# A change to a kernel

A Trainium2 kernel in Tile. Each change is traced through the code before it is run; then its result is given, and at the end why.

## The inputs

From the reference program:

~~~python
kernel_name = 'mk_adj_preln_d2_adj_512_c6f238'
~~~

The reference program's inputs, by name, type and shape:

~~~text
x: float32 [64, 256, 512]
adj: bool [64, 256, 256]
L0_gnn_map_w: float32 [512, 512]
L0_gnn_map_b: float32 [512]
L0_gnn_q_w: float32 [512, 512]
L0_gnn_q_b: float32 [512]
L0_gnn_k_w: float32 [512, 512]
L0_gnn_k_b: float32 [512]
L0_gnn_gcn_map_w: float32 [512, 512]
L0_gnn_gcn_map_b: float32 [512]
L0_gnn_gcn_W: float32 [64, 64]
L1_gnn_Wq: float32 [512, 256]
L1_gnn_Wk: float32 [512, 256]
L1_gnn_Wv: float32 [512, 256]
L1_gnn_Wo: float32 [256, 512]
L1_gnn_bo: float32 [512]
~~~

## The kernel

This version passes the check below. Parts that the changes do not touch are left out, as marked.

~~~python
from contextlib import ExitStack
import concourse.bass as bass
import concourse.tile as tile
from concourse import mybir
from concourse.masks import make_identity
from concourse._compat import with_exitstack
F32 = mybir.dt.float32
BF16 = mybir.dt.bfloat16
I32 = mybir.dt.int32
U8 = mybir.dt.uint8
U16 = mybir.dt.uint16
AF = mybir.ActivationFunctionType
ALU = mybir.AluOpType
AX = mybir.AxisListType
BIG = 2.0 ** 100
LN_EPS = 1e-5
COS_EPS = 1e-8
THRESHOLD = 0.1
SUM_MAX = 2.0 ** 60
class Weights:
    BLOCKS = ((0, 0), (1, 0), (1, 1), (0, 1))
    def __init__(self, nc, const, a):
        P, D, DH = 128, a["x"].shape[2], 64
        self.nc, self.const, self.a = nc, const, a
        self.ident = const.tile([P, P], F32, name="ident")
        make_identity(nc, self.ident)
        self.gb = const.tile([P, D // P], F32, name="gb")
        nc.gpsimd.dma_start(out=self.gb, in_=a["gcn_map_b"].rearrange("(c p) -> p c", p=P))
        self.below = const.tile([P, 1], F32, name="below")
        nc.vector.memset(self.below, -THRESHOLD)
        self.ones = const.tile([P, DH], F32, name="ones")
        nc.vector.memset(self.ones, 1.0)
        self.blk32 = const.tile([P, 32], F32, name="blk32")
# ... lines 34 to 36 left out
        self.two = const.tile([P, 2, 32], F32, name="two")
# ... lines 38 to 40 left out
        self.wc = const.tile([P, 7, D // P // 2, D // 2], F32, name="wc")
        self.bc = const.tile([P, D], F32, name="bc")
    def load_w(self, key, name):
        ap = self.a[key]
        t = self.const.tile([128, ap.shape[0] // 128, ap.shape[1]], F32, name=name)
        self.nc.sync.dma_start(out=t, in_=ap.rearrange("(c p) f -> p c f", p=128))
        return t
    def load_seven(self, keys, name, queues=1):
        aps = [self.a[k] for k in (keys if isinstance(keys, tuple) else (keys, keys))]
        half = aps[0].shape[0] // 2
        width = aps[0].shape[1] if isinstance(keys, tuple) else aps[0].shape[1] // 2
        t = self.const.tile([128, 7, half // 128, width], F32, name=name)
        for n, (i, j) in enumerate(self.BLOCKS):
            f = 0 if isinstance(keys, tuple) else j * width
            block = aps[j][i * half:(i + 1) * half, f:f + width]
            queue = (self.nc.sync, self.nc.scalar)[n % queues]
            queue.dma_start(out=t[:, n], in_=block.rearrange("(c p) f -> p c f", p=128))
        return t
    def finish_seven(self, t):
        sub = self.nc.vector.tensor_sub
        sub(t[:, 5], t[:, 2], t[:, 3])
        sub(t[:, 3], t[:, 3], t[:, 0])
        sub(t[:, 4], t[:, 2], t[:, 3])
        sub(t[:, 6], t[:, 1], t[:, 4])
    def load_b(self, key, name):
        ap = self.a[key]
        t = self.const.tile([128, ap.shape[0] // 128], F32, name=name)
        self.nc.gpsimd.dma_start(out=t, in_=ap.rearrange("(c p) -> p c", p=128))
        return t
    def load_map(self):
        self.wm, self.bm = self.load_seven("map_wT", "wm", 2), self.load_b("map_b", "bm")
    def load_scores(self):
        self.wq, self.bq = self.load_seven("q_wT", "wq"), self.load_b("q_b", "bq")
        self.wk, self.bk = self.load_seven("k_wT", "wk"), self.load_b("k_b", "bk")
    def load_rest(self):
        self.wv1 = self.load_seven("Wv", "wv1")
        self.wqk1 = self.load_seven(("Wq", "Wk"), "wqk1")
        self.wo1 = self.load_w("Wo", "wo1")
        bo = self.a["bo"]
        self.bo_b = self.const.tile([128, bo.shape[0]], F32, name="bo_b")
        self.nc.sync.dma_start(out=self.bo_b, in_=bass.AP(tensor=bo.tensor, offset=bo.offset,
                                                            ap=[[0, 128], [1, bo.shape[0]]]))
    def load_folded(self, gws):
        gw = self.a["gcn_map_w"].rearrange("(c p) f -> p c f", p=128)
        for k, t in enumerate(gws):
            self.nc.sync.dma_start(out=t, in_=gw[:, 2 * k:2 * k + 2, :])
    def load_twice(self, gt):
        self.nc.vector.memset(gt, 0.0)
        for j in range(2):
            self.nc.gpsimd.dma_start(out=gt[j * 64:(j + 1) * 64, j * 64:(j + 1) * 64], in_=self.a["gcn_WT"])
    def fold(self, gws, gt, bank, put, cs):
        nc, P = self.nc, 128
        NKC = self.gb.shape[1]
        for c in cs:
            p = bank(f"p_wc{c}", [P, NKC * P])
            for k in range(NKC):
                nc.tensor.matmul(p[:, k * P:(k + 1) * P], gws[k // 2][:, k % 2, c * P:(c + 1) * P], gt,
                                 start=True, stop=True)
            put(c, p)
    def spread_bias(self, gbb):
        self.nc.vector.tensor_copy(gbb, self.gb[:, :, None].to_broadcast([128, self.gb.shape[1], 128]))
    def fold_bias(self, gbb, gt, bank):
        nc, P = self.nc, 128
        NKC = self.gb.shape[1]
        p = bank("p_bc", [P, NKC * P])
        for k in range(NKC):
            nc.tensor.matmul(p[:, k * P:(k + 1) * P], gbb[:, k, :], gt, start=True, stop=True)
        nc.scalar.copy(self.bc, p)
    def put_seven(self, c, p):
        i, k = divmod(c, self.wc.shape[2])
        half = self.wc.shape[3]
        for j in range(2):
            self.nc.scalar.copy(self.wc[:, self.BLOCKS.index((i, j)), k, :], p[:, j * half:(j + 1) * half])
@with_exitstack
def fast_path(ctx, tc, a, w, chk, out):
    nc = tc.nc
    x, adj = a["x"], a["adj"]
    B, S, D = x.shape
    P, DH = 128, 64
    H0, NKC = D // DH, D // P
    INNER = a["Wq"].shape[1]
    H1, NIC = INNER // DH, INNER // P
    NT = S // P
    SCALE = DH ** -0.5
    io = ctx.enter_context(tc.tile_pool(name="io", bufs=4))
    sb2 = ctx.enter_context(tc.tile_pool(name="sb2", bufs=2))
    sb1 = ctx.enter_context(tc.tile_pool(name="sb1", bufs=1))
    small = ctx.enter_context(tc.tile_pool(name="small", bufs=4))
    dram = ctx.enter_context(tc.tile_pool(name="dram", bufs=2, space=bass.MemoryType.DRAM))
    ring = ctx.enter_context(tc.tile_pool(name="ring", bufs=8, space=bass.MemoryType.PSUM))
# ... lines 131 to 133 left out
    def bank(name, shape=(P, 2, S), dtype=F32):
        return ring.tile(list(shape), dtype, tag="bank", name=name)
    class Graph:
        pass
    def load(i):
        g = Graph()
        g.i, g.e, g.d, g.far = i, {}, {}, {}
        g.xs = io.tile([P, NT, D], F32, tag="xs", name=f"xs{i}")
        nc.sync.dma_start(out=g.xs, in_=x_t[i])
        g.ad = io.tile([P, NT, S], U8, tag="ad", name=f"ad{i}", bufs=3)
        nc.sync.dma_start(out=g.ad, in_=adj_t[i])
        return g
    def moments(g, tag):
        st = small.tile([P, NT, 6], F32, tag="st", name=f"st{tag}", bufs=2)
        g.mv = small.tile([P, NT, 2], F32, tag="mv", name=f"mv{tag}")
        for t in range(NT):
            nc.vector.bn_stats(st[:, t, :], g.xs[:, t, :])
            nc.vector.bn_aggr(g.mv[:, t, :], st[:, t, :])
        g.rs = small.tile([P, NT], F32, tag="rs", name=f"rs{tag}")
        nc.vector.tensor_scalar_add(g.rs, g.mv[:, :, 1], LN_EPS)
    def deviations(g):
        nc.scalar.activation(g.rs, g.rs, AF.Sqrt)
        nc.vector.reciprocal(g.rs, g.rs)
    def normalized(g, tag):
        g.xn = []
        for t in range(NT):
            xn = sb2.tile([P, D], F32, tag="xn", name=f"xn{tag}_{t}")
            nc.vector.tensor_scalar(xn, g.xs[:, t, :], g.mv[:, t, 0:1], g.rs[:, t:t + 1],
                                    op0=ALU.subtract, op1=ALU.mult)
            g.xn.append(xn)
    def turned(g, tag, home):
        hT = sb1.tile([P, NKC, S], F32, tag=home, name=f"hT{tag}")
        for t, xn in enumerate(g.xn):
            p = bank(f"p_t{tag}_{t}", [P, NKC, P])
            for c in range(NKC):
                nc.tensor.transpose(p[:, c, :], xn[:, c * P:(c + 1) * P], w.ident)
            nc.scalar.activation(hT[:, :, t * P:(t + 1) * P], p, AF.Relu)
        return hT
    def below_zero(g):
        g.less = small.tile([P, NT], F32, tag="less", name=f"less{g.i}", bufs=2)
        nc.vector.tensor_scalar_mul(g.less, g.mv[:, :, 0], -1.0)
    def shifts(g, tag):
        g.shift = small.tile([P, NT], F32, tag="shift", name=f"shift{tag}")
        for t in range(NT):
            nc.scalar.activation(g.shift[:, t:t + 1], g.less[:, t:t + 1], AF.Copy, scale=g.rs[:, t:t + 1])
        g.flat = sb1.tile([P, NT, 2, D], U16, tag="kT", name=f"flat{tag}")
        g.turn = sb1.tile([P, 2, NKC, S], U16, tag="nT", name=f"turn{tag}")
    def scaled(g, tag, t):
        g.xn = sb2.tile([P, D], F32, tag="xn", name=f"xn{tag}_{t}")
        nc.scalar.activation(g.xn, g.xs[:, t, :], AF.Relu, bias=g.shift[:, t:t + 1], scale=g.rs[:, t:t + 1])
    def sent(g, t):
        bits = g.xn.bitcast(U16).rearrange("p (d k) -> p k d", k=2)
        for k in range(2):
            nc.scalar.copy(g.flat[:, t, k, :], bits[:, k, :])
            nc.sync.dma_start_transpose(out=g.turn[:, k, :, t * P:(t + 1) * P], in_=g.flat[:, t, k, :])
    def joined(g, tag):
        g.hT = sb1.tile([P, NKC, S], F32, tag="hT", name=f"hT{tag}")
        g.bits = g.hT.bitcast(U16).rearrange("p c (q k) -> p k c q", k=2)
    def join(g, k):
        nc.scalar.copy(g.bits[:, k], g.turn[:, k])
    HC = NKC // 2
    def left_factors(src, tag, name, between=lambda: None):
        a = [src[:, HC * k:HC * (k + 1), t * P:(t + 1) * P] for t in range(2) for k in range(2)]
        ss = sb1.tile([P, 4, HC, P], F32, tag=tag, name=f"{tag}{name}")
        nc.gpsimd.tensor_add(ss[:, 0], a[2], a[3])
        nc.gpsimd.tensor_sub(ss[:, 1], ss[:, 0], a[0])
        between()
        nc.gpsimd.tensor_sub(ss[:, 2], a[0], a[2])
        nc.gpsimd.tensor_sub(ss[:, 3], a[1], ss[:, 1])
        return a + [ss[:, k] for k in range(4)]
    def seven_products(left, wt, bias, dst, name, tokens_first=False):
        a11, a12, a21, a22, s1, s2, s3, s4 = left
        opened = set()
        def product(p, region, block, src):
            for c in range(HC):
                if tokens_first:
                    nc.tensor.matmul(region, src[:, c, :], wt[:, block, c, :],
                                     start=p not in opened, stop=True, skip_group_check=True)
                    opened.add(p)
                    continue
                for f in range(HC):
                    nc.tensor.matmul(region[:, f, :], wt[:, block, c, f * P:(f + 1) * P], src[:, c, :],
                                     start=p not in opened, stop=True, skip_group_check=True)
                    opened.add(p)
        shape = [P, HC * P] if tokens_first else [P, HC, P]
        def biased(region, features, what):
            t = sb2.tile(shape, F32, tag=f"u{what}", name=f"u{what}{name}")
            if bias is None:
                nc.scalar.copy(t, region)
                return t
            if tokens_first:
                nc.vector.tensor_add(t, region, bias[:, features * HC * P:(features + 1) * HC * P])
                return t
            for f in range(HC):
                m = HC * features + f
                nc.scalar.activation(t[:, f, :], region[:, f, :], AF.Identity, bias=bias[:, m:m + 1])
            return t
        def out(tokens, features, x, y):
            if tokens_first:
                d = dst[:, tokens, HC * P * features:HC * P * (features + 1)]
            else:
                d = dst[:, HC * features:HC * (features + 1), tokens * P:(tokens + 1) * P]
            nc.vector.tensor_add(d, x, y)
        p24 = bank(f"{name}_24", [P, 2] + shape[1:])
        product("24", p24[:, 0], 1, a12)
        if tokens_first:
            yield
        product("24", p24[:, 1], 6, a22)
        p2 = biased(p24[:, 0], 0, 2)
        p4 = biased(p24[:, 1], 0, 4)
        yield
        pz = bank(f"{name}_z", shape)
        product("z", pz, 0, a11)
        out(0, 0, pz, p2)
        p53 = bank(f"{name}_53", [P, 2] + shape[1:])
        product("53", p53[:, 0], 3, s1)
        product("53", p53[:, 1], 2, s4)
        p5 = biased(p53[:, 0], 1, 5)
        yield
        product("z", pz, 4, s2)
        u4 = sb1.tile(shape, F32, tag="uu", name=f"uu{name}")
        nc.vector.tensor_add(u4, pz, p5)
        out(0, 1, p53[:, 1], u4)
        yield
        product("z", pz, 5, s3)
        out(1, 1, pz, p5)
        out(1, 0, pz, p4)
        yield
    def both_homes(i):
        return sb1.tile([P, NT, S], F32, tag="v", name=f"homes{i}")
    def edges(g, home=None):
        adb = (both_homes(g.i) if home is None else home)[:, 1, :].bitcast(BF16).rearrange("p (t q) -> p t q", q=S)
        nc.gpsimd.tensor_scalar(adb, g.ad, -1.0, 1.0, op0=ALU.mult, op1=ALU.add)
        g.keep = small.tile([P, NT], F32, tag="keep", name=f"keep{g.i}")
        nc.gpsimd.tensor_copy(g.keep, adb[:, :, 0])
        g.mask = sb2.tile([P, NT, S], BF16, tag="mask", name=f"mask{g.i}", bufs=3)
        for t in range(NT):
            nc.sync.dma_start_transpose(out=g.mask[:, :, t * P:(t + 1) * P], in_=adb[:, t, :])
    def mapped(g):
        g.mT = sb1.tile([P, NKC, S], F32, tag="mT", name=f"mT{g.i}")
        return seven_products(g.left_h, w.wm, w.bm, g.mT, f"p_m{g.i}")
    def squares(g):
        g.sq = sb1.tile([P, NKC, S], F32, tag="wide", name=f"sq{g.i}")
        for n in range(2):
            c = slice(2 * n, 2 * n + 2)
            nc.scalar.activation(g.sq[:, c, :], g.mT[:, c, :], AF.Square)
    def halved(g, between=lambda: None):
        g.left_m = left_factors(g.mT, "sm", g.i, between)
    def messages(g):
        g.sem = sb2.tile([P, NT, D], F32, tag="sem", name=f"sem{g.i}")
        return seven_products(g.left_h, w.wc, w.bc, g.sem, f"p_s{g.i}", tokens_first=True)
    def norms(g):
        p = bank(f"p_n{g.i}", [P, S])
        for c in range(NKC):
            nc.tensor.matmul(p[32 * c:32 * (c + 1), :], w.blk32, g.sq[:, c, :], start=True, stop=True)
        return p
    def lengths(g, p):
        g.rn = sb1.tile([P, S], F32, tag="rn", name=f"rn{g.i}")
        nc.vector.tensor_scalar_max(g.rn, p, COS_EPS * COS_EPS)
    def sent_by_head(rows, step, name):
        n = P // step
        by = dram.tile([n // 2, 2, S], F32, tag=f"by{step}", name=f"by_{name}")
        nc.sync.dma_start(out=by.rearrange("c s q -> (c s) q"), in_=rows[::step, :])
        return by
    def by_head(by, dst):
        for s in range(2):
            nc.sync.dma_start(out=dst[s * DH:(s + 1) * DH],
                              in_=by[None, :, s, :].to_broadcast([DH, by.shape[0], S]))
    def spread(g):
        g.nT = sb1.tile([P, NKC, S], F32, tag="nT", name=f"nT{g.i}")
        by_head(sent_by_head(g.rn, 16, f"rn{g.i}"), g.nT)
    def units(g):
        nc.vector.tensor_mul(g.nT, g.nT, g.mT)
    def queries(g):
        g.qT = sb1.tile([P, NKC, S], F32, tag="qT", name=f"qT{g.i}")
        return seven_products(g.left_m, w.wq, w.bq, g.qT, f"p_q{g.i}")
    def keys(g):
        g.kT = sb1.tile([P, NKC, S], F32, tag="kT", name=f"kT{g.i}")
        return seven_products(g.left_m, w.wk, w.bk, g.kT, f"p_k{g.i}")
    def products(rows, cols, c, name):
        ps = [bank(f"{name}_{s}", [P, NT, S]) for s in range(2)]
        for j in range(NT):
            for s in range(2):
                h = slice(s * DH, (s + 1) * DH)
                nc.tensor.matmul(ps[s][:, j, :], rows[h, c, j * P:(j + 1) * P], cols[h, c, :], start=True, stop=True)
        return ps
    def exps(ps, name):
        e = sb2.tile([P, 2, NT * S], F32, tag="e", name=f"e{name}", bufs=6)
        for s, p in enumerate(ps):
            nc.scalar.activation(e[:, s, :], p.rearrange("p j q -> p (j q)"), AF.Exp, scale=SCALE)
        return e
    def masked(e, mask, edges):
        m = mask.rearrange("p j q -> p (j q)")[:, None, :].to_broadcast([P, 2, NT * S])
        if edges:
            nc.vector.scalar_tensor_tensor(e, m, 0.5, e, op0=ALU.is_lt, op1=ALU.mult)
        else:
            nc.vector.tensor_mul(e, e, m)
    def halves(e, name):
        d = sb2.tile([P, 2, S], F32, tag="d", name=f"d{name}", bufs=6)
        nc.gpsimd.tensor_add(d, e[:, :, :S], e[:, :, S:])
        return d
    def weighed(av, n, vs, q, h0):
        for j in range(NT):
            for s in range(2):
                nc.tensor.matmul(av[s * DH:(s + 1) * DH, n, :], vs[:, j, (h0 + s) * DH:(h0 + s + 1) * DH],
                                 q[:, s, j * S:(j + 1) * S], start=(j == 0), stop=(j == NT - 1))
    def cosines(g, c):
        ps = [bank(f"co{g.i}_{c}_{s}", [P, NT, S]) for s in range(2)]
        for j in range(NT):
            for s in range(2):
                h = slice(s * DH, (s + 1) * DH)
                nc.tensor.matmul(ps[s][:, j, j * P:], g.nT[h, c, j * P:(j + 1) * P], g.nT[h, c, j * P:],
                                 start=(j == 0), stop=True, skip_group_check=True)
        return ps
    def far_off(g, c, co):
        up = sb2.tile([P, 2, P], BF16, tag="up", name=f"up{g.i}_{c}", bufs=4)
        for s, p in enumerate(co):
            nc.scalar.activation(up[:, s, :], p[:, 0, P:], AF.Relu, bias=w.below)
            for lo, hi in ((0, S), (S + P, 2 * S)):
                e = g.e[c][:, s, lo:hi]
                nc.vector.scalar_tensor_tensor(e, p.rearrange("p j q -> p (j q)")[:, lo:hi], THRESHOLD, e,
                                               op0=ALU.is_gt, op1=ALU.mult)
        g.far[c] = sb2.tile([P, 2, P], BF16, tag="far", name=f"far{g.i}_{c}", bufs=4)
        nc.sync.dma_start_transpose(out=g.far[c], in_=up.rearrange("p s q -> p (s q)"))
    def far_added(g, c, half):
        nc.gpsimd.tensor_add(g.d[c], g.d[c], g.e[c][:, :, half * S:(half + 1) * S])
    def far_back(g, c):
        e = g.e[c][:, :, S:S + P]
        nc.vector.scalar_tensor_tensor(e, g.far[c], 0.0, e, op0=ALU.is_gt, op1=ALU.mult)
    def values(g, n):
        av = bank(f"av{g.i}_{n}")
        for c in (2 * n, 2 * n + 1):
            weighed(av, c - 2 * n, g.sem, g.e[c], 2 * c)
        return av
    def unsigned(g, n, av):
        nc.scalar.activation(g.avs[:, 2 * n:2 * n + 2, :], av, AF.Relu)
    def heads_sent(g, n, av):
        bits = av.bitcast(U16).rearrange("p c (q k) -> p k c q", k=2)
        if n == 0:
            g.heads = sb1.tile([P, 2, NKC, NT, P], U16, tag="sh", name=f"heads{g.i}")
        for k in range(2):
            flat = g.avs[:, 2 * n + k, :].bitcast(U16)
            nc.scalar.copy(flat.rearrange("p (c q) -> p c q", q=S), bits[:, k])
            nc.sync.dma_start_transpose(out=g.heads[:, k, 2 * n:2 * n + 2].rearrange("p c t f -> p (c t) f"), in_=flat)
    def heads_joined(g, n):
        bits = g.sem.bitcast(U16).rearrange("p t (c f k) -> p k c t f", k=2, f=P)
        c = slice(2 * n, 2 * n + 2)
        for k in range(2):
            nc.scalar.copy(bits[:, k, c], g.heads[:, k, c])
    def sums(g, parts, name):
        sm = bank(f"{name}{g.i}", [P, S])
        summed(sm, parts, range(NKC))
        return sm
    def summed(sm, parts, cs):
        for c in cs:
            ps = parts(c)
            for j, part in enumerate(ps):
                for s in range(2):
                    n, k = divmod(2 * c + s, 4)
                    nc.tensor.matmul(sm[32 * k:32 * (k + 1), :], w.two[:, n, :], part[:, s, :],
                                     start=(n == 0 and j == 0), stop=(n == 1 and j == len(ps) - 1))
    def total(g, sm):
        g.homes = both_homes(g.i)
        g.sms = g.homes[:, 0, :]
        nc.scalar.activation(g.sms, sm, AF.Copy, accum_out=chk[:, g.i, 0:1])
    def both(e):
        return [e[:, :, m * S:(m + 1) * S] for m in range(NT)]
    def sums_back(g):
        rt = bank(f"rt{g.i}", [P, NT, P])
        for t in range(NT):
            nc.tensor.transpose(rt[:, t, :], g.sms[:, t * P:(t + 1) * P], w.ident)
        r = small.tile([P, NT, 2, 4], F32, tag="r", name=f"r{g.i}", bufs=1)
        nc.vector.reciprocal(r, rt.rearrange("p t (k n) -> p t n k", n=32)[:, :, :2, :])
        rc = small.tile([P, NT, 2, 4], F32, tag="rc", name=f"rc{g.i}", bufs=1)
        nc.scalar.activation(rc, r, AF.Copy, accum_out=chk[:, g.i, 1:2])
        g.rk = small.tile([P, NT, H0], F32, tag="rk", name=f"rk{g.i}", bufs=1)
        for t in range(NT):
            nc.vector.tensor_scalar_mul(g.rk[:, t, :], r[:, t].rearrange("p n k -> p (n k)"), g.keep[:, t:t + 1])
    def heads_added(g, t):
        o = sb2.tile([P, H0, DH], F32, tag="xn", name=f"o{g.i}_{t}")
        nc.vector.scalar_tensor_tensor(o, g.sem[:, t, :].rearrange("p (h d) -> p h d", d=DH), 0.0,
                                       g.rk[:, t, :, None].to_broadcast([P, H0, DH]), op0=ALU.max, op1=ALU.mult)
        nc.vector.tensor_add(g.xs[:, t, :], g.xs[:, t, :], o.rearrange("p h d -> p (h d)"))
    def heads_back(g):
        for t in range(NT):
            p = bank(f"p_l{g.i}_{t}", [P, NKC, P])
            for c in range(NKC):
                nc.tensor.transpose(p[:, c, :], g.avs[:, c, t * P:(t + 1) * P], w.ident)
            o = sb2.tile([P, H0, DH], F32, tag="xn", name=f"o{g.i}_{t}")
            nc.vector.tensor_mul(o, p.rearrange("p c (h d) -> p (c h) d", d=DH),
                                 g.rk[:, t, :, None].to_broadcast([P, H0, DH]))
            nc.gpsimd.tensor_add(g.xs[:, t, :], g.xs[:, t, :], o.rearrange("p h d -> p (h d)"))
    def queries_keys1(g):
        g.left = left_factors(g.h1T, "sh", f"1_{g.i}")
        qk = sb1.tile([P, 2 * NIC, S], F32, tag="qk1", name=f"qk1_{g.i}")
        g.q1T, g.k1T = qk[:, :NIC, :], qk[:, NIC:, :]
        return seven_products(g.left, w.wqk1, None, qk, f"p_qk1{g.i}")
    def values_in(g):
        a11, a12, a21, a22, s1, s2, s3, s4 = g.left
        HI = INNER // 2
        g.v = sb1.tile([P, NT, INNER], F32, tag="v", name=f"v{g.i}")
        opened = set()
        def product(p, region, block, src):
            for c in range(HC):
                nc.tensor.matmul(region, src[:, c, :], w.wv1[:, block, c, :], start=p not in opened, stop=True,
                                 skip_group_check=True)
                opened.add(p)
        def copied(region, what):
            t = sb2.tile([P, HI], F32, tag=f"u{what}", name=f"u{what}v{g.i}")
            nc.scalar.copy(t, region)
            return t
        def out(t, f, x, y):
            nc.vector.tensor_add(g.v[:, t, HI * f:HI * (f + 1)], x, y)
        p24 = bank(f"p_v{g.i}_24", [P, 2, HI])
        product("24", p24[:, 0], 1, a12)
        p2 = copied(p24[:, 0], 2)
        yield
        pz = bank(f"p_v{g.i}_z", [P, HI])
        product("z", pz, 0, a11)
        out(0, 0, pz, p2)
        p53 = bank(f"p_v{g.i}_53", [P, 2, HI])
        product("53", p53[:, 0], 3, s1)
        p5 = copied(p53[:, 0], 5)
        yield
        product("z", pz, 4, s2)
        u4 = sb1.tile([P, HI], F32, tag="uu", name=f"uuv{g.i}")
        nc.vector.tensor_add(u4, pz, p5)
        product("53", p53[:, 1], 2, s4)
        yield
        product("z", pz, 5, s3)
        product("24", p24[:, 1], 6, a22)
        p4 = copied(p24[:, 1], 4)
        out(0, 1, p53[:, 1], u4)
        out(1, 1, pz, p5)
        out(1, 0, pz, p4)
        yield
    def values1(b):
        av = bank(f"av1_{b.i}")
        for c in range(NIC):
            weighed(av, c, b.v, b.e1[c], 2 * c)
        return av
    def own(b, home):
        own = sb1.tile([P, 2, NIC, S], F32, tag=home, name=f"own{b.i}")
        b.avs1, b.z = own[:, 0], own[:, 1]
    def sums1(b, parts):
        zb = bank(f"zb{b.i}", [P, S])
        for c in range(NIC):
            ps = parts(c)
            for j, part in enumerate(ps):
                for s in range(2):
                    h = 2 * c + s
                    nc.tensor.matmul(zb[32 * h:32 * (h + 1), :], w.ones[:, :32], part[:, s, :],
                                     start=(j == 0), stop=(j == len(ps) - 1))
        b.zb = zb
    def summed_up(b):
        nc.scalar.activation(b.zb, b.zb, AF.Copy, accum_out=chk[:, b.i, 2:3])
    def inverted(b):
        b.rz = sb1.tile([P, S], F32, tag="rz", name=f"rz{b.i}")
        nc.vector.reciprocal(b.rz, b.zb)
        b.by = sent_by_head(b.rz, 32, f"rz{b.i}")
    def spread_inverses(b):
        by_head(b.by, b.z)
    def divided(b):
        nc.vector.tensor_mul(b.avs1, b.avs1, b.z)
    def result(b, t):
        p = bank(f"p_o{b.i}_{t}", [P, D])
        for c in range(NIC):
            nc.tensor.matmul(p, b.avs1[:, c, t * P:(t + 1) * P], w.wo1[:, c, :], start=(c == 0), stop=(c == NIC - 1))
        nc.vector.tensor_add(b.xs[:, t, :], p, b.xs[:, t, :])
    def period(i):
        g, nx = graphs[i], graphs[i + 1]
        b, n2 = graphs.get(i - 1), graphs.get(i + 2)
        def off_edges(*cs):
            for c in cs:
                masked(g.e[c], g.mask, edges=False)
        def halved_sums(*cs):
            for c in cs:
                g.d[c] = halves(g.e[c], f"0_{i}_{c}")
        if b:
            b.e1 = [exps(products(b.k1T, b.q1T, c, f"sc1_{b.i}_{c}"), f"1_{b.i}_{c}") for c in range(NIC)]
        for c in range(NKC):
            g.e[c] = exps(products(g.kT, g.qT, c, f"sc0_{i}_{c}"), f"0_{i}_{c}")
        if b:
            for c in range(NIC):
                masked(b.e1[c], b.mask, edges=True)
        m, s = mapped(nx), messages(nx)
        next(m)
        next(s)
        if n2:
            nc.scalar.activation(n2.rs, n2.rs, AF.Sqrt)
        off_edges(0, 1)
        halved_sums(1, 0)
        if b:
            b.d1 = [halves(b.e1[c], f"1_{b.i}_{c}") for c in range(NIC)]
        units(g)
        next(m)
        off_edges(2)
        if n2:
            nc.vector.reciprocal(n2.rs, n2.rs)
        halved_sums(2)
        next(m)
        next(s)
        next(m)
        for c in range(NKC):
            far_off(g, c, cosines(g, c))
            if c == 0:
                off_edges(3)
                halved(nx, lambda: halved_sums(3))
        for c in range(NKC):
            far_added(g, c, 0)
        squares(nx)
        if n2:
            shifts(n2, f"0_{n2.i}")
            scaled(n2, f"0_{n2.i}", 0)
        q = queries(nx)
        next(q)
        if n2:
            sent(n2, 0)
            scaled(n2, f"0_{n2.i}", 1)
        if b:
            sums1(b, lambda c: [b.d1[c]])
            own(b, "qk1")
            inverted(b)
        p_n = norms(nx)
        next(s)
        if n2:
            sent(n2, 1)
        if b:
            spread_inverses(b)
            summed_up(b)
        next(q)
        lengths(nx, p_n)
        for c in range(2):
            far_back(g, c)
            far_added(g, c, 1)
        next(s)
        next(q)
        for c in range(2, NKC):
            far_back(g, c)
            far_added(g, c, 1)
        next(s)
        g.avs = sb1.tile([P, NKC, S], F32, tag="wide", name=f"avs{i}")
        for n in range(2):
            heads_sent(g, n, values(g, n))
        if b:
            nc.scalar.copy(b.avs1, values1(b))
        heads_joined(g, 0)
        total(g, sums(g, lambda c: [g.d[c]], "sm"))
        next(q)
        if b:
            divided(b)
        heads_joined(g, 1)
        k = keys(nx)
        next(k)
        sums_back(g)
        heads_added(g, 0)
        if b:
            nc.scalar.activation(b.rz, b.rz, AF.Copy, accum_out=chk[:, b.i, 3:4])
        if n2:
            joined(n2, f"0_{n2.i}")
            join(n2, 0)
        next(k)
        heads_added(g, 1)
        if n2:
            edges(n2, g.homes)
        moments(g, f"1_{i}")
        deviations(g)
        normalized(g, f"1_{i}")
        next(k)
# ... lines 603 to 605 left out
        nc.scalar.activation(nx.rn, nx.rn, AF.Sqrt)
        nc.scalar.activation(spare[:, 1:], spare[:, :1], AF.Exp)
        if b:
            for t in range(NT):
                result(b, t)
            nc.sync.dma_start(out=out_t[b.i], in_=b.xs)
        if i + 3 < B:
            graphs[i + 3] = load(i + 3)
        g.h1T = turned(g, f"1_{i}", "wide")
        if n2:
            join(n2, 1)
        j = queries_keys1(g)
        for t in range(NT):
            nc.gpsimd.tensor_add(g.xs[:, t, :], g.xs[:, t, :], w.bo_b)
        next(k)
        next(j)
        v = values_in(g)
        next(v)
        nc.vector.reciprocal(nx.rn, nx.rn)
        spread(nx)
        for step in (j, v, j, v, j, v):
            next(step)
        if n2:
            n2.left_h = left_factors(n2.hT, "sh", n2.i)
        if i + 3 < B:
            moments(graphs[i + 3], f"0_{i + 3}")
            below_zero(graphs[i + 3])
    def closing():
        g, b = graphs[B - 1], graphs.get(B - 2)
        for c in range(NKC):
            g.e[c] = exps(products(g.kT, g.qT, c, f"sc0_{g.i}_{c}"), f"0_{g.i}_{c}")
        units(g)
        co = [cosines(g, c) for c in range(3)]
        for c in range(NKC):
            masked(g.e[c], g.mask, edges=False)
        se = sums(g, lambda c: both(g.e[c]), "se")
        for c in range(3):
            far_off(g, c, co[c])
        first = sb1.tile([P, S], F32, tag="rn", name="first")
        nc.scalar.activation(first, se, AF.Copy, accum_out=chk[:, g.i, 0:1])
# ... lines 646 to 650 left out
        if b:
            for c in range(NIC):
                masked(b.e1[c], b.mask, edges=True)
        g.avs = sb1.tile([P, NKC, S], F32, tag="wide", name=f"avs{g.i}")
        for n in range(2):
            unsigned(g, n, values(g, n))
        nc.scalar.activation(spare[:, 1:], spare[:, :1], AF.Sqrt)
# ... lines 658 to 660 left out
        g.sms = sb2.tile([P, S], F32, tag="d", name=f"sms{g.i}", bufs=6)
# ... lines 662 to 671 left out
        if b:
            nc.scalar.copy(b.avs1, av)
        normalized(g, f"1_{g.i}")
        kept_busy(9, "warm1")
        nc.scalar.activation(spare[:, 1:], spare[:, :1], AF.Exp)
        if b:
            inverted(b)
            spread_inverses(b)
        g.h1T = turned(g, f"1_{g.i}", "wide")
        j = queries_keys1(g)
# ... lines 682 to 684 left out
        for step in (j, v, j, v, j, v, j, v):
            next(step)
        g.e1 = [exps(products(g.k1T, g.q1T, c, f"sc1_{g.i}_{c}"), f"1_{g.i}_{c}") for c in range(NIC)]
# ... lines 688 to 706 left out
        spent = sb2.tile([P, NIC, S], F32, tag="xn", name="spent")
        nc.scalar.activation(spent, z, AF.Copy, accum_out=chk[:, g.i, 2:3])
        nc.scalar.activation(spent, g.z, AF.Copy, accum_out=chk[:, g.i, 3:4])
# ... lines 710 to 715 left out
    def normal_input(g):
        g.hT = turned(g, f"0_{g.i}", "hT")
        g.left_h = left_factors(g.hT, "sh", g.i)
    def kept_busy(n, name):
        p = bank(name, [P, P])
        for _ in range(n):
            nc.tensor.matmul(p, w.ident, w.ident, start=True, stop=True)
    with tc.manual_schedule():
        spare = small.tile([P, 2], F32, tag="spare", name="spare", bufs=1)
        nc.vector.memset(spare, 0.0)
        graphs = {0: load(0)}
        w.load_map()
        gws = [sb2.tile([P, 2, D], F32, tag="e", name=f"gw{k}", bufs=6) for k in range(2)]
        w.load_folded(gws)
        gt = sb2.tile([P, P], F32, tag="e", name="gt", bufs=6)
# ... lines 731 to 734 left out
        def normal(n):
            moments(graphs[n], f"0_{n}")
            deviations(graphs[n])
            normalized(graphs[n], f"0_{n}")
# ... lines 739 to 744 left out
        gbb = sb2.tile([P, NKC, P], F32, tag="xn", name="gbb")
# ... lines 746 to 771 left out
        for step in (k, q, k, q, k, s, s, s, s):
            next(step)
        if B > 1:
            graphs[1].hT = turned(graphs[1], "0_1", "hT")
        next(s)
        if B > 1:
            graphs[1].left_h = left_factors(graphs[1].hT, "sh", 1)
        if B > 2:
            moments(graphs[2], "0_2")
            below_zero(graphs[2])
# ... lines 782 to 785 left out
def general_path(ctx, tc, a, w, out):
    nc = tc.nc
    x, adj = a["x"], a["adj"]
    B, S, D = x.shape
    P, DH = 128, 64
    H0, NKC = D // DH, D // P
    INNER = a["Wq"].shape[1]
    H1, NIC = INNER // DH, INNER // P
    NT = S // P
    SCALE = DH ** -0.5
    one = ctx.enter_context(tc.tile_pool(name="gone", bufs=1))
    wq = one.tile([P, NKC, D], F32, tag="gwq", name="gwq")
    nc.sync.dma_start(out=wq, in_=a["q_wT"].rearrange("(c p) f -> p c f", p=P))
    wm = one.tile([P, NKC, D], F32, tag="gwm", name="gwm")
    nc.sync.dma_start(out=wm, in_=a["map_wT"].rearrange("(c p) f -> p c f", p=P))
    wc = one.tile([P, NKC, D], F32, tag="gwc", name="gwc")
    two = ctx.enter_context(tc.tile_pool(name="gtwo", bufs=2))
    gws = [two.tile([P, 2, D], F32, tag="ge", name=f"ggw{k}") for k in range(2)]
    w.load_folded(gws)
    gt = one.tile([P, P], F32, tag="ggt", name="ggt")
    w.load_twice(gt)
    ident_b = one.tile([P, P], BF16, tag="gident", name="gident")
    nc.vector.tensor_copy(ident_b, w.ident)
    wv1 = one.tile([P, NKC, INNER], F32, tag="gWv", name="gWv")
    nc.sync.dma_start(out=wv1, in_=a["Wv"].rearrange("(c p) f -> p c f", p=P))
    wk = one.tile([P, NKC, D], F32, tag="gwk", name="gwk")
    nc.sync.dma_start(out=wk, in_=a["k_wT"].rearrange("(c p) f -> p c f", p=P))
    wq1, wk1 = (one.tile([P, NKC, INNER], F32, tag=f"g{k}", name=f"g{k}") for k in ("Wq", "Wk"))
    for t, k in ((wq1, "Wq"), (wk1, "Wk")):
        nc.sync.dma_start(out=t, in_=a[k].rearrange("(c p) f -> p c f", p=P))
    small = ctx.enter_context(tc.tile_pool(name="gsmall", bufs=4))
    ps2 = ctx.enter_context(tc.tile_pool(name="gps2", bufs=2, space=bass.MemoryType.PSUM))
    ps1 = ctx.enter_context(tc.tile_pool(name="gps1", bufs=4, space=bass.MemoryType.PSUM))
    blk = one.tile([P, P], F32, tag="gblk", name="gblk")
# ... lines 820 to 825 left out
    def bank(name, shape):
        return ps1.tile(shape, F32, tag="gbank", name=name)
    def norm_relu_T(xs, tag):
        hT = one.tile([P, NKC, S], F32, tag="ghT", name=f"ghT{tag}")
        for t in range(NT):
            st = small.tile([P, 6], F32, tag="gst", name=f"gst{tag}_{t}")
            mv = small.tile([P, 2], F32, tag="gmv", name=f"gmv{tag}_{t}")
            rs = small.tile([P, 1], F32, tag="grs", name=f"grs{tag}_{t}")
# ... lines 834 to 838 left out
            xn = two.tile([P, D], F32, tag="gxn", name=f"gxn{tag}_{t}")
# ... lines 840 to 845 left out
    def features_first(wt, src, m, name):
        p = bank(name, [P, S])
        nk = wt.shape[1]
        for c in range(nk):
            nc.tensor.matmul(p, wt[:, c, m * P:(m + 1) * P], src[:, c, :], start=(c == 0), stop=(c == nk - 1))
        return p
    def tokens_first(wt, src, t, name):
        nk, width = wt.shape[1], wt.shape[2]
        p = bank(name, [P, width])
        for c in range(nk):
            nc.tensor.matmul(p, src[:, c, t * P:(t + 1) * P], wt[:, c, :], start=(c == 0), stop=(c == nk - 1))
        return p
    def exp_scores(neg, qT, kT, t, c0, name, sums=None):
        sc = ps2.tile([P, 2, 2, S], F32, tag="gsc", name=f"gsc{name}")
# ... lines 860 to 866 left out
        mx = small.tile([P, 2, 2], F32, tag="gmx", name=f"gmx{name}")
        nc.vector.tensor_reduce(mx, sc, AX.X, ALU.max)
        nc.vector.tensor_scalar_mul(mx, mx, -SCALE)
        e = two.tile([P, 2, 2, S], F32, tag="ge", name=f"ge{name}")
# ... lines 871 to 876 left out
    def mix(e, v, h0, name):
        eT = two.tile([P, 2, 2, NT, P], F32, tag="geT", name=f"geT{name}")
# ... lines 879 to 893 left out
    with tc.For_i(0, B) as b:
        xs = one.tile([P, NT, D], F32, tag="gxs", name="gxs")
        nc.sync.dma_start(out=xs, in_=x_t[:, bass.ds(b * NT, NT), :])
        ad = one.tile([P, NT, S], U8, tag="gad", name="gad")
        nc.sync.dma_start(out=ad, in_=adj_t[:, bass.ds(b * NT, NT), :])
        neg0 = one.tile([P, NT, S], BF16, tag="gneg0", name="gneg0")
        nc.gpsimd.tensor_scalar(neg0, ad, -BIG, 0.0, op0=ALU.mult, op1=ALU.add)
        neg1 = one.tile([P, NT, S], BF16, tag="gneg1", name="gneg1")
        nc.gpsimd.tensor_scalar(neg1, ad, -1.0, BIG, op0=ALU.add, op1=ALU.mult)
        keep = one.tile([P, NT], F32, tag="gkeep", name="gkeep")
        nc.gpsimd.tensor_scalar(keep, ad[:, :, 0], -1.0, 1.0, op0=ALU.mult, op1=ALU.add)
        hT = norm_relu_T(xs, "0")
        mT = one.tile([P, NKC, S], F32, tag="gmT", name="gmT")
        nT = one.tile([P, NKC, S], F32, tag="gnT", name="gnT")
# ... lines 908 to 910 left out
        sem = one.tile([P, NT, H0, DH + 1], F32, tag="gsem", name="gsem")
# ... lines 912 to 916 left out
        for m in range(NKC):
            sq = two.tile([P, S], F32, tag="gsq", name=f"gsq{m}")
# ... lines 919 to 921 left out
            rn = two.tile([P, S], F32, tag="grn", name=f"grn{m}")
# ... lines 923 to 926 left out
        qT = one.tile([P, NKC, S], F32, tag="gqT", name="gqT")
        kT = one.tile([P, NKC, S], F32, tag="gkT", name="gkT")
# ... lines 929 to 933 left out
        for t in range(NT):
            for g in range(H0 // 4):
                name = f"0_{t}_{g}"
                zs = small.tile([P, 4], F32, tag="gzs", name=f"gzs{name}")
                e = exp_scores(neg0, qT, kT, t, 2 * g, name, sums=zs)
                co = ps2.tile([P, 2, 2, S], F32, tag="gsc", name=f"gco{name}")
# ... lines 940 to 946 left out
                r = small.tile([P, 4], F32, tag="gr", name=f"gr{name}")
# ... lines 948 to 950 left out
                o = two.tile([P, 4, DH], F32, tag="go", name=f"go{name}")
# ... lines 952 to 955 left out
        hT = norm_relu_T(xs, "1")
        for t in range(NT):
            nc.gpsimd.tensor_add(xs[:, t, :], xs[:, t, :], w.bo_b)
        q1T = one.tile([P, NIC, S], F32, tag="gq1T", name="gq1T")
        k1T = one.tile([P, NIC, S], F32, tag="gk1T", name="gk1T")
# ... lines 961 to 963 left out
        v = one.tile([P, NT, H1, DH + 1], F32, tag="gv", name="gv")
# ... lines 965 to 968 left out
        for t in range(NT):
# ... lines 970 to 972 left out
            r = small.tile([P, 4], F32, tag="gr", name=f"gr{name}")
            nc.vector.reciprocal(r, av[:, :, DH])
            o = two.tile([P, 4, DH], F32, tag="go", name=f"go{name}")
# ... lines 976 to 980 left out
            oT = two.tile([P, NIC, P], F32, tag="goT", name=f"goT{name}")
# ... lines 982 to 985 left out
            y = two.tile([P, D], F32, tag="gy", name=f"gy{name}")
# ... lines 987 to 1009 left out
):
# ... lines 1011 to 1013 left out
    P = 128
    const = ctx.enter_context(tc.tile_pool(name="const", bufs=1))
    w = Weights(nc, const, a)
    B = x.shape[0]
    chk = const.tile([P, B, 4], F32, name="chk")
    nc.vector.memset(chk, 0.0)
    fast_path(tc, a, w, chk, out)
    bad = const.tile([1, 1], I32, name="bad")
    with tc.tile_pool(name="fps", bufs=1, space=bass.MemoryType.PSUM) as psum:
        nc.vector.tensor_single_scalar(chk, chk, SUM_MAX, op=ALU.is_le)
        ok = const.tile([P, 1], F32, name="ok")
        nc.vector.tensor_reduce(ok, chk, AX.XY, ALU.min)
        p = psum.tile([1, P], F32, name="p_ok")
        nc.tensor.transpose(p, ok, w.ident)
        low = const.tile([1, 1], F32, name="low")
# ... lines 1029 to 1032 left out
_INS = ["x", "adj", "L0_gnn_map_w", "L0_gnn_map_b", "L0_gnn_q_w", "L0_gnn_q_b", "L0_gnn_k_w", "L0_gnn_k_b",
        "L0_gnn_gcn_map_w", "L0_gnn_gcn_map_b", "L0_gnn_gcn_W", "L1_gnn_Wq", "L1_gnn_Wk", "L1_gnn_Wv",
        "L1_gnn_Wo", "L1_gnn_bo"]
_TRANSPOSED = {"L0_gnn_map_w", "L0_gnn_q_w", "L0_gnn_k_w", "L0_gnn_gcn_W"}
def kernel(**inputs):
# ... lines 1038 to 1044 left out
    for name in _INS:
# ... lines 1046 to 1048 left out
        args.append(nc.dram_tensor(f"in_{name}_dram", a.shape, _mybir.dt.from_np(a.dtype), kind="ExternalInput").ap())
    o = nc.dram_tensor("out_0_dram", inputs["x"].shape, _mybir.dt.float32, kind="ExternalOutput").ap()
# ... lines 1051 to 1055 left out
~~~

## The check

Each version is built for the chip and then run in the instruction-level simulator with its race detector on. The run must end, and the outputs must be finite and agree with the reference within bounds. A version can fail by a data race, a semaphore race, a deadlock, NaN or inf, wrong values, a read of memory that it has not written, or a refusal by the build. The simulator fills memory that was never written with NaN and refuses most reads of bytes that still belong to an earlier tile. Tile gives a tile its slot at its first write; tiles of one tag take their slots in the order in which the code first writes them, while other ready work may be reordered; a deadlock over slots is found when the kernel is built.

## Change 1, to the kernel above

~~~diff
--- before.py
+++ after.py
@@ -38,6 +38,8 @@
         nc.vector.memset(self.two, 0.0)
         for n in range(2):
             nc.vector.memset(self.two[:, n, n:n + 1], 1.0)
+        self.root = const.tile([P, 2], F32, name="root")
+        nc.vector.memset(self.root, -0.5)
         self.wc = const.tile([P, 7, D // P // 2, D // 2], F32, name="wc")
         self.bc = const.tile([P, D], F32, name="bc")
     def load_w(self, key, name):
@@ -143,17 +145,18 @@
         g.ad = io.tile([P, NT, S], U8, tag="ad", name=f"ad{i}", bufs=3)
         nc.sync.dma_start(out=g.ad, in_=adj_t[i])
         return g
-    def moments(g, tag):
-        st = small.tile([P, NT, 6], F32, tag="st", name=f"st{tag}", bufs=2)
-        g.mv = small.tile([P, NT, 2], F32, tag="mv", name=f"mv{tag}")
-        for t in range(NT):
-            nc.vector.bn_stats(st[:, t, :], g.xs[:, t, :])
-            nc.vector.bn_aggr(g.mv[:, t, :], st[:, t, :])
-        g.rs = small.tile([P, NT], F32, tag="rs", name=f"rs{tag}")
-        nc.vector.tensor_scalar_add(g.rs, g.mv[:, :, 1], LN_EPS)
+    def moments(g, tag, ts=range(NT)):
+        if 0 in ts:
+            g.st = small.tile([P, NT, 6], F32, tag="st", name=f"st{tag}", bufs=2)
+            g.mv = small.tile([P, NT, 2], F32, tag="mv", name=f"mv{tag}")
+        for t in ts:
+            nc.vector.bn_stats(g.st[:, t, :], g.xs[:, t, :])
+            nc.vector.bn_aggr(g.mv[:, t, :], g.st[:, t, :])
+        if NT - 1 in ts:
+            g.rs = small.tile([P, NT], F32, tag="rs", name=f"rs{tag}")
+            nc.vector.tensor_scalar_add(g.rs, g.mv[:, :, 1], LN_EPS)
     def deviations(g):
-        nc.scalar.activation(g.rs, g.rs, AF.Sqrt)
-        nc.vector.reciprocal(g.rs, g.rs)
+        nc.gpsimd.tensor_tensor(g.rs, g.rs, w.root, op=ALU.pow)
     def normalized(g, tag):
         g.xn = []
         for t in range(NT):
@@ -228,12 +231,12 @@
                 m = HC * features + f
                 nc.scalar.activation(t[:, f, :], region[:, f, :], AF.Identity, bias=bias[:, m:m + 1])
             return t
-        def out(tokens, features, x, y):
+        def out(tokens, features, x, y=None):
             if tokens_first:
                 d = dst[:, tokens, HC * P * features:HC * P * (features + 1)]
             else:
                 d = dst[:, HC * features:HC * (features + 1), tokens * P:(tokens + 1) * P]
-            nc.vector.tensor_add(d, x, y)
+            nc.vector.tensor_add(d, x, d if y is None else y)
         p24 = bank(f"{name}_24", [P, 2] + shape[1:])
         product("24", p24[:, 0], 1, a12)
         if tokens_first:
@@ -247,17 +250,16 @@
         out(0, 0, pz, p2)
         p53 = bank(f"{name}_53", [P, 2] + shape[1:])
         product("53", p53[:, 0], 3, s1)
-        product("53", p53[:, 1], 2, s4)
         p5 = biased(p53[:, 0], 1, 5)
         yield
         product("z", pz, 4, s2)
-        u4 = sb1.tile(shape, F32, tag="uu", name=f"uu{name}")
-        nc.vector.tensor_add(u4, pz, p5)
-        out(0, 1, p53[:, 1], u4)
+        out(0, 1, pz, p5)
+        product("53", p53[:, 1], 2, s4)
         yield
         product("z", pz, 5, s3)
+        out(0, 1, p53[:, 1])
+        out(1, 0, pz, p4)
         out(1, 1, pz, p5)
-        out(1, 0, pz, p4)
         yield
     def both_homes(i):
         return sb1.tile([P, NT, S], F32, tag="v", name=f"homes{i}")
@@ -322,6 +324,17 @@
         for s, p in enumerate(ps):
             nc.scalar.activation(e[:, s, :], p.rearrange("p j q -> p (j q)"), AF.Exp, scale=SCALE)
         return e
+    def scores(g):
+        for cs in ((0, 1), (2, 3)):
+            ps = {c: [bank(f"sc0_{g.i}_{c}_{s}", [P, NT, S]) for s in range(2)] for c in cs}
+            for j in range(NT):
+                for c in cs:
+                    for s in range(2):
+                        h = slice(s * DH, (s + 1) * DH)
+                        nc.tensor.matmul(ps[c][s][:, j, :], g.kT[h, c, j * P:(j + 1) * P], g.qT[h, c, :],
+                                         start=(j == 0), stop=True, skip_group_check=True)
+            for c in cs:
+                g.e[c] = exps(ps[c], f"0_{g.i}_{c}")
     def masked(e, mask, edges):
         m = mask.rearrange("p j q -> p (j q)")[:, None, :].to_broadcast([P, 2, NT * S])
         if edges:
@@ -500,69 +513,50 @@
         for c in range(NIC):
             nc.tensor.matmul(p, b.avs1[:, c, t * P:(t + 1) * P], w.wo1[:, c, :], start=(c == 0), stop=(c == NIC - 1))
         nc.vector.tensor_add(b.xs[:, t, :], p, b.xs[:, t, :])
+    def attended(g, *cs):
+        for c in cs:
+            masked(g.e[c], g.mask, edges=False)
+            g.d[c] = halves(g.e[c], f"0_{g.i}_{c}")
     def period(i):
         g, nx = graphs[i], graphs[i + 1]
         b, n2 = graphs.get(i - 1), graphs.get(i + 2)
-        def off_edges(*cs):
-            for c in cs:
-                masked(g.e[c], g.mask, edges=False)
-        def halved_sums(*cs):
-            for c in cs:
-                g.d[c] = halves(g.e[c], f"0_{i}_{c}")
         if b:
             b.e1 = [exps(products(b.k1T, b.q1T, c, f"sc1_{b.i}_{c}"), f"1_{b.i}_{c}") for c in range(NIC)]
         for c in range(NKC):
-            g.e[c] = exps(products(g.kT, g.qT, c, f"sc0_{i}_{c}"), f"0_{i}_{c}")
-        if b:
-            for c in range(NIC):
-                masked(b.e1[c], b.mask, edges=True)
+            far_off(g, c, cosines(g, c))
+        for c in range(NKC):
+            far_added(g, c, 0)
         m, s = mapped(nx), messages(nx)
         next(m)
         next(s)
+        next(m)
         if n2:
-            nc.scalar.activation(n2.rs, n2.rs, AF.Sqrt)
-        off_edges(0, 1)
-        halved_sums(1, 0)
-        if b:
-            b.d1 = [halves(b.e1[c], f"1_{b.i}_{c}") for c in range(NIC)]
-        units(g)
+            moments(n2, f"0_{n2.i}", (0,))
         next(m)
-        off_edges(2)
+        next(m)
+        halved(nx)
+        next(s)
         if n2:
-            nc.vector.reciprocal(n2.rs, n2.rs)
-        halved_sums(2)
-        next(m)
-        next(s)
-        next(m)
-        for c in range(NKC):
-            far_off(g, c, cosines(g, c))
-            if c == 0:
-                off_edges(3)
-                halved(nx, lambda: halved_sums(3))
-        for c in range(NKC):
-            far_added(g, c, 0)
-        squares(nx)
+            moments(n2, f"0_{n2.i}", (1,))
+            below_zero(n2)
+            deviations(n2)
+        q = queries(nx)
+        next(q)
         if n2:
             shifts(n2, f"0_{n2.i}")
             scaled(n2, f"0_{n2.i}", 0)
-        q = queries(nx)
+            sent(n2, 0)
+        if b:
+            b.d1 = []
+            for c in range(NIC):
+                masked(b.e1[c], b.mask, edges=True)
+                b.d1.append(halves(b.e1[c], f"1_{b.i}_{c}"))
+        next(s)
         next(q)
         if n2:
-            sent(n2, 0)
             scaled(n2, f"0_{n2.i}", 1)
-        if b:
-            sums1(b, lambda c: [b.d1[c]])
-            own(b, "qk1")
-            inverted(b)
-        p_n = norms(nx)
-        next(s)
-        if n2:
             sent(n2, 1)
-        if b:
-            spread_inverses(b)
-            summed_up(b)
-        next(q)
-        lengths(nx, p_n)
+        squares(nx)
         for c in range(2):
             far_back(g, c)
             far_added(g, c, 1)
@@ -572,72 +566,88 @@
             far_back(g, c)
             far_added(g, c, 1)
         next(s)
-        g.avs = sb1.tile([P, NKC, S], F32, tag="wide", name=f"avs{i}")
+        g.avs = sb1.tile([P, NKC, S], F32, tag="hT", name=f"avs{i}")
         for n in range(2):
             heads_sent(g, n, values(g, n))
         if b:
+            own(b, "qk1")
             nc.scalar.copy(b.avs1, values1(b))
+        if b:
+            sums1(b, lambda c: [b.d1[c]])
+            inverted(b)
         heads_joined(g, 0)
         total(g, sums(g, lambda c: [g.d[c]], "sm"))
+        lengths(nx, norms(nx))
+        if b:
+            summed_up(b)
         next(q)
-        if b:
-            divided(b)
         heads_joined(g, 1)
         k = keys(nx)
         next(k)
         sums_back(g)
-        heads_added(g, 0)
-        if b:
-            nc.scalar.activation(b.rz, b.rz, AF.Copy, accum_out=chk[:, b.i, 3:4])
+        next(k)
         if n2:
             joined(n2, f"0_{n2.i}")
             join(n2, 0)
+        heads_added(g, 0)
+        if b:
+            nc.scalar.activation(b.rz, b.rz, AF.Copy, accum_out=chk[:, b.i, 3:4])
         next(k)
         heads_added(g, 1)
         if n2:
             edges(n2, g.homes)
-        moments(g, f"1_{i}")
+        if b:
+            for t in range(NT):
+                nc.gpsimd.tensor_add(b.xs[:, t, :], b.xs[:, t, :], w.bo_b)
+            spread_inverses(b)
+        nc.scalar.activation(nx.rn, nx.rn, AF.Sqrt)
+        nc.scalar.activation(spare[:, 1:], spare[:, :1], AF.Exp)
+        next(k)
+        moments(g, f"1_{i}", (0,))
+        if b:
+            divided(b)
+        moments(g, f"1_{i}", (1,))
         deviations(g)
-        normalized(g, f"1_{i}")
-        next(k)
         if i == 0:
             w.finish_seven(w.wqk1)
             w.finish_seven(w.wv1)
-        nc.scalar.activation(nx.rn, nx.rn, AF.Sqrt)
-        nc.scalar.activation(spare[:, 1:], spare[:, :1], AF.Exp)
-        if b:
-            for t in range(NT):
-                result(b, t)
+        scores(nx)
+        normalized(g, f"1_{i}")
+        if b:
+            result(b, 0)
+        last = i + 2 == B
+        attend = (lambda *cs: [masked(nx.e[c], nx.mask, edges=False) for c in cs]) if last else (
+            lambda *cs: attended(nx, *cs))
+        g.h1T = turned(g, f"1_{i}", "wide")
+        j = queries_keys1(g)
+        attend(0)
+        nc.vector.reciprocal(nx.rn, nx.rn)
+        if n2:
+            join(n2, 1)
+        spread(nx)
+        if b:
+            result(b, 1)
             nc.sync.dma_start(out=out_t[b.i], in_=b.xs)
         if i + 3 < B:
             graphs[i + 3] = load(i + 3)
-        g.h1T = turned(g, f"1_{i}", "wide")
-        if n2:
-            join(n2, 1)
-        j = queries_keys1(g)
-        for t in range(NT):
-            nc.gpsimd.tensor_add(g.xs[:, t, :], g.xs[:, t, :], w.bo_b)
-        next(k)
+        attend(1)
         next(j)
         v = values_in(g)
         next(v)
-        nc.vector.reciprocal(nx.rn, nx.rn)
-        spread(nx)
-        for step in (j, v, j, v, j, v):
+        next(j)
+        attend(2)
+        for step in (v, j, v, j, v):
             next(step)
+        units(nx)
         if n2:
             n2.left_h = left_factors(n2.hT, "sh", n2.i)
-        if i + 3 < B:
-            moments(graphs[i + 3], f"0_{i + 3}")
-            below_zero(graphs[i + 3])
+        attend(3)
     def closing():
         g, b = graphs[B - 1], graphs.get(B - 2)
-        for c in range(NKC):
-            g.e[c] = exps(products(g.kT, g.qT, c, f"sc0_{g.i}_{c}"), f"0_{g.i}_{c}")
-        units(g)
+        if b:
+            for t in range(NT):
+                nc.gpsimd.tensor_add(b.xs[:, t, :], b.xs[:, t, :], w.bo_b)
         co = [cosines(g, c) for c in range(3)]
-        for c in range(NKC):
-            masked(g.e[c], g.mask, edges=False)
         se = sums(g, lambda c: both(g.e[c]), "se")
         for c in range(3):
             far_off(g, c, co[c])
@@ -654,7 +664,6 @@
         g.avs = sb1.tile([P, NKC, S], F32, tag="wide", name=f"avs{g.i}")
         for n in range(2):
             unsigned(g, n, values(g, n))
-        nc.scalar.activation(spare[:, 1:], spare[:, :1], AF.Sqrt)
         if not b:
             w.finish_seven(w.wqk1)
             w.finish_seven(w.wv1)
@@ -673,7 +682,6 @@
             nc.scalar.copy(b.avs1, av)
         normalized(g, f"1_{g.i}")
         kept_busy(9, "warm1")
-        nc.scalar.activation(spare[:, 1:], spare[:, :1], AF.Exp)
         if b:
             inverted(b)
             spread_inverses(b)
@@ -774,11 +782,11 @@
         if B > 1:
             graphs[1].hT = turned(graphs[1], "0_1", "hT")
         next(s)
+        scores(g)
+        attended(g, *range(NKC))
+        units(g)
         if B > 1:
             graphs[1].left_h = left_factors(graphs[1].hT, "sh", 1)
-        if B > 2:
-            moments(graphs[2], "0_2")
-            below_zero(graphs[2])
         for i in range(B - 1):
             period(i)
         closing()
~~~

### Trace

1. Hunks in order.
 - `__init__` adds `root`, [128, 2] F32 at -0.5.
 - `moments` takes `ts` and keeps `g.st`; `deviations` becomes a gpsimd `pow`.
 - `seven_products` drops tag "uu", sums region (0,1) in `dst`, and moves the s4 product later.
 - `scores` opens four PSUM banks at a time; `attended` masks and halves.
 - `period` is reordered: cosines first, moments of n2 inside, `avs` in tag "hT", the scores of nx at the end, `units(nx)` at the end, and the `bo_b` add one period later.
 - `closing` loses its scores, units, masks and two table warmers, and gains the add for b.
 - The preamble gains `scores(g)`, `attended`, `units(g)` and loses graph 2's moments.

2. Does the split `moments` read unwritten bytes? Call `(0,)` makes `st` and `mv` and fills t=0. Call `(1,)` fills t=1, then makes `rs` from `g.mv[:, :, 1]`. `below_zero(n2)` reads both means only after `(1,)`. For n2 and for g the two calls are not interleaved with another graph's `st`, which has bufs=2. The preamble no longer does graph 2, but period 0 has n2 = 2. Every n2 from 2 to B-1 is reached once.

3. Is `pow` sound? `g.rs` is [128, NT], and `halves`, `left_factors` and `far_off` all work with NT = 2, matching `root`. All operands are F32 in SBUF, so GpSimd's ban on PSUM is not touched. var + 1e-5 is positive, so the power is finite and equals the former sqrt plus reciprocal. The Trainium skill does not say whether the GpSimd two-tensor form takes a power; no printed line refuses it. This stays a small open risk.

4. `seven_products`: "53" is a full bank, 2 x 256 fp32 = 2 KiB. The s1 product opens with start=True, which clears the bits of the whole bank; later columns of the first region find clear bits and overwrite. After the yield, `product("53", p53[:, 1], 2, s4)` has start False and its columns are still clear, so it overwrites, then accumulates over c. `p5` was read from the first half in between; data there does not change.
 Values: `out(0, 1, pz, p5)` stores z after s2 plus p5; after the yield, `out(0, 1, p53[:, 1])` adds the s4 product to it. That is the old u4 sum. `product("z", pz, 5, s3)` comes after the read of pz by the add, and Tile orders that pair. One PSUM operand per VectorE add holds.

5. `scores`: each `ps[c][s]` is [128, 2, 256] fp32, one bank. j=0 starts and clears the bank; j=1 has start False on columns still clear, so it overwrites. s=0 and s=1 are different row halves but use different banks, so no row-tile collision arises. Four banks fill, are read by the exps, then four more.

6. Are the generators stepped enough? m: four yields, four `next(m)` before `halved`. s: five yields; one before m's second step, one after `halved`, one before q's second, then two in the far_back part. q: four, the last before `keys`. k: four, the last before `scores(nx)`. j: 1+1+2 = 4. v: 1+3 = 4. So kT and qT are complete when `scores(nx)` reads them.

7. Could the eight-slot PSUM ring deadlock? Take the strictest reading, where tile n needs tile n-8 finished by earlier code. From m: p24 of m is 1, p24 of s 2, m's z and 53 are 3, 4, q's p24 5, s's pair 6, 7, q's pair 8, 9, av 10, 11, av1 12, zb 13, sm 14, p_n 15, k's p24 16, rt 17, k's pair 18, 19. Tile 9 needs 1: m ended. Tiles 10 to 15 need 2 to 7: s and m ended. Tile 16 needs 8: `next(q)` precedes `k = keys(nx)`. Tile 17 needs 9, likewise. The eight score tiles, 20 to 27, need 12 to 19, all read by then (`summed_up` is before). Then result, two turned, result, j's p24, v's p24, j's pair, v's pair. v's p24 lives to v's end, with only four tiles after it before the period closes. No cycle.

8. Single-slot tags.
 - "hT": nx.hT is read by m and s, both ended before `heads_sent` first writes `avs`; `join(n2, 0)` comes after `heads_joined(g, 1)`, so the avs transposes are earlier code.
 - "wide": `sq` is read by `norms(nx)` before `turned` writes h1T.
 - "nT": cosines(g) run first; `sent(n2, 0)` then fills turn; `join(n2, 1)` stands before `spread(nx)`.
 - "kT": the scores of g ran in the previous period (or preamble), so flat may take the slot; keys(nx) comes after both `sent` calls.
 - "mT": `units(nx)` ends the period, before the next `mapped`.
 - "qk1": `result(b, 1)` precedes `next(j)`; creating j writes only "sh".
 - "v": `values1(b)` precedes `total(g, ...)`, and `edges` precedes values_in.

9. "e" with six slots: preamble gw0, gw1, gt take three, then e(0) takes 3, 4, 5, 0. Does 0 come free? gw0 is read by the fold that fills `wc`; the messages that use it ran before `scores(g)`. e(1) takes 1 to 4 after `values(g, n)`; b.e1 takes 5, 0. Live tiles never exceed 4 + 2. "d" likewise: four plus two, with the old four read in `sums` before `attend(0)`. Mask bufs=3: b.mask is read in `masked(b.e1[c], ...)` before `edges(n2, ...)`.

10. Are the values of the softmax unchanged? Mask, halve, then cosine filter, then far_added: same order per c as before. When `i + 2 == B` only masks run, and `closing` sums `both(g.e[c])`, as it did before. For B = 1 the preamble masks. `bo_b`: each b gets one add, after `normalized` in its own period and before `result`; closing covers B-2. g = B-1 was never served by a period, so its handling lies in unchanged left-out lines.
 b's chain: `sums1`, `inverted`, `spread_inverses`, `divided`, `result` stays in order; z is written before `divided` reads it.

11. The preamble uses `g`, whose binding is in left-out lines, as are graph 0's spread and edges. The removed first lines of period 0 needed the same nT, mask, kT and qT, and no printed line between the new place and there writes them. Only the name itself is unseen.

12. Weighing: no ordering, slot or value fault was found. The riskiest new access is `avs` in slot "hT" shared with nx's input, closed by the fifth `next(s)` before it and by `joined` after `heads_joined`. Residual doubt is the gpsimd `pow` and the unseen `g`. The forecast is that it should pass.

Verdict before the run: it passes the check (chance of passing: 82 in 100).

### Result

The version passed the check.

## Why change 1 passed

A near version deadlocked:

~~~text
DeadlockException: Deadlock detected!
Tile uup_k0_429 (needed by I-430, InstTensorTensor from kernel.py::257) is waiting for a slot of tag 'uu' of pool 'sb1' (bufs=1); all of that tag's slots are held by uup_q0_419.
If the tiles on a line above must be live at the same time, raise bufs= for their tag or give some of them another tag.
  line 1057, in kernel: with _tile.TileContext(nc) as tc:
~~~

From that version to this one (the hunks that bear on the fault; 6 others are left out):

~~~diff
--- before.py
+++ after.py
@@ -232,10 +232,10 @@
                 nc.scalar.activation(t[:, f, :], region[:, f, :], AF.Identity, bias=bias[:, m:m + 1])
             return t
-        def out(tokens, features, x, y):
+        def out(tokens, features, x, y=None):
             if tokens_first:
                 d = dst[:, tokens, HC * P * features:HC * P * (features + 1)]
             else:
                 d = dst[:, HC * features:HC * (features + 1), tokens * P:(tokens + 1) * P]
-            nc.vector.tensor_add(d, x, y)
+            nc.vector.tensor_add(d, x, d if y is None else y)
         p24 = bank(f"{name}_24", [P, 2] + shape[1:])
         product("24", p24[:, 0], 1, a12)
@@ -254,10 +254,9 @@
         yield
         product("z", pz, 4, s2)
-        u4 = sb1.tile(shape, F32, tag="uu", name=f"uu{name}")
-        nc.vector.tensor_add(u4, pz, p5)
+        out(0, 1, pz, p5)
         product("53", p53[:, 1], 2, s4)
         yield
         product("z", pz, 5, s3)
-        out(0, 1, p53[:, 1], u4)
+        out(0, 1, p53[:, 1])
         out(1, 0, pz, p4)
         out(1, 1, pz, p5)
~~~

The place most likely to break is the one-slot tag `uu` while two `seven_products` generators run in turn. The near version wrote `nc.vector.tensor_add(u4, pz, p5)` before a `yield` and read u4 only in the next step, at `out(0, 1, p53[:, 1], u4)`. The preamble steps `(k, q, k, q, k, s, s, s, s)`. If the last k and the last q there are their fourth steps (the earlier ones are left out), q's third step writes `uup_q0_419`, then k's third step asks for a slot before q's fourth step reads q's tile.

The message names exactly this: `uup_k0_429` waits on tag 'uu' of 'sb1' (bufs=1), held by `uup_q0_419`. The language's rule decides it: tiles of one tag share `bufs` slots and a slot is held until the last accessor; the k tile's write stands ahead of that reader in the written order, which `tc.manual_schedule()` keeps on VectorE for both adds.

Change 1 holds the partial sum in `dst`: `out(0, 1, pz, p5)` writes it, and after the `yield` `out(0, 1, p53[:, 1])` adds the s4 product in place through `d if y is None else y`. The partial sum no longer holds a slot of the tag `uu` across the `yield`; `p2`, `p4` and `p5` still cross yields, in tags of `sb2` with two slots. In the kernel before the change, u4 was written and read within one step. `values_in` still carries its `uu` tile across a `yield`, but no `seven_products` asks for that slot now.

The trace in hindsight. The trace reached the right outcome without weighing the risk that the near version hit. Step 1 notes that tag "uu" is dropped, and step 4 proves that the value equals "the old u4 sum", but neither asks who would hold the single slot across the moved `yield`; step 8's list of single-slot tags omits `uu`, which `values_in` still uses. Step 12 names `avs` in "hT" instead, a real and correctly closed access.

The generator counts in step 6 and the ring count in step 7 recount correctly. Step 7's reason for tiles 10 to 15, "s and m ended", does not cover tile 13, which needs tile 5, q's p24, while q is still open; that bank is free because q's first step already reads both its halves.

Steps 10 to 12 leaned partly on left-out lines, the binding of `g` among them. The pass settles that binding and the gpsimd `pow` for the build and the simulator; a chip run is not run.

To carry over. When a temporary's write and read are moved to opposite sides of a `yield` in a generator that is interleaved with others, check that its tag has a slot for every generator that can be between the two; adding into the destination avoids the slot.
